# A change to a kernel

A Trainium2 kernel in raw Bass. Each change is traced through the code before it is run; then its result is given, and at the end why.

## The inputs

The reference program's inputs, by name, type and shape:

~~~text
x: float32 [8, 256, 256]
ctx_1024: float32 [8, 77, 256]
fside_BxS2_0: float32 [8, 77]
mask_BxS2_bk0: bool [8, 77]
g_xattn: float32 [4]
g_ffn: float32 [4]
L0_xattn_Wq: float32 [256, 256]
L0_xattn_bq: float32 [256]
L0_xattn_Wk: float32 [256, 256]
L0_xattn_bk: float32 [256]
L0_xattn_Wv: float32 [256, 256]
L0_xattn_bv: float32 [256]
L0_ffn_gate_w: float32 [8, 256]
L0_ffn_gate_bias: float32 [8]
L0_ffn_w1: float32 [8, 256, 256]
L0_ffn_w3: float32 [8, 256, 256]
L0_ffn_w2: float32 [8, 256, 256]
L0_ffn_sw1: float32 [512, 256]
L0_ffn_sw3: float32 [512, 256]
L0_ffn_sw2: float32 [256, 512]
L1_xattn_Wq: float32 [256, 256]
L1_xattn_Wk: float32 [256, 256]
L1_xattn_Wv: float32 [256, 256]
L1_xattn_Wo: float32 [256, 256]
L1_ffn_centroids: float32 [8, 256]
L1_ffn_ln_g: float32 [8, 256]
L1_ffn_ln_b: float32 [8, 256]
L1_ffn_w1: float32 [8, 256, 1024]
L1_ffn_b1: float32 [8, 1024]
L1_ffn_w2: float32 [8, 1024, 256]
L1_ffn_b2: float32 [8, 256]
L2_xattn_ln_x_g: float32 [256]
L2_xattn_ln_x_b: float32 [256]
L2_xattn_ln_l_g: float32 [256]
L2_xattn_ln_l_b: float32 [256]
L2_xattn_q_gamma: float32 [64]
L2_xattn_k_gamma: float32 [64]
L2_xattn_W_q: float32 [256, 256]
L2_xattn_W_kv: float32 [256, 512]
L2_xattn_W_out: float32 [256, 256]
L2_xattn_b_out: float32 [256]
L2_ffn_Ws1: float32 [256, 128]
L2_ffn_Ws2: float32 [128, 256]
L2_ffn_W1: float32 [8, 256, 128]
L2_ffn_W2: float32 [8, 128, 256]
L2_ffn_Wr: float32 [256, 8]
L3_xattn_Wq: float32 [256, 256]
L3_xattn_bq: float32 [256]
L3_xattn_Wkv: float32 [256, 512]
L3_xattn_bkv: float32 [512]
L3_xattn_Wp: float32 [256, 256]
L3_xattn_bp: float32 [256]
L3_ffn_Wg: float32 [256, 8]
L3_ffn_bg: float32 [8]
L3_ffn_We: float32 [8, 256, 256]
L3_ffn_be: float32 [8, 256]
~~~

## The kernel

This version passes the check below. Parts that the changes do not touch are left out, as marked.

~~~python
from contextlib import ExitStack
import concourse.bass as bass
import numpy as np
from concourse import mybir
F32 = mybir.dt.float32
BF16 = mybir.dt.bfloat16
I32 = mybir.dt.int32
U8 = mybir.dt.uint8
ALU = mybir.AluOpType
ACT = mybir.ActivationFunctionType
AX_X = mybir.AxisListType.X
P = 128
BATCH, SEQ, DIM = 8, 256, 256
TOKENS = BATCH * SEQ
TILES = TOKENS // P
TPB = SEQ // P
KD = DIM // P
KEYS = 77
CTX = BATCH * KEYS
EXPERTS = 8
LN_EPS = 1e-5
ROOM = 4608
def wait(eng, sem, value):
    if isinstance(value, int) and value <= 0:
        return
    eng.wait_ge(sem, value)
# ... lines 27 to 55 left out
        sb = self.sb
# ... lines 57 to 60 left out
        self.powers = sb("powers", [P, 5], F32)
        self.keep = sb("keep", [P, TILES, DIM], F32)
        self.bank = ctx.enter_context(nc.psum_tensor("bank", [P, 8, 512], F32))
# ... lines 64 to 66 left out
        self.logits = Logits(self)
# ... lines 68 to 73 left out
    def sb(self, name, shape, dt):
        return self.ctx.enter_context(self.nc.sbuf_tensor(name, shape, dt))
class Logits:
# ... lines 77 to 83 stand in the diff
            last = pe.matmul(self.out[:, t * EXPERTS:(t + 1) * EXPERTS], self.chip.xnT[:, k, t * P:(t + 1) * P],
                             self.weights[:, k, :], start=(k == 0), stop=(k == KD - 1))
        return last
    def some(self, pe, n, norm):
        for _ in range(n):
            pe.wait_ge(norm.copied, self.taken + 1)
            self.tile(pe)
# ... lines 91 to 97 left out
        self.chip, self.nc, self.name, self.ctx = chip, chip.nc, name, ctx
    def sb(self, name, shape, dt=F32):
        return self.ctx.enter_context(self.nc.sbuf_tensor(f"{self.name}_{name}", shape, dt))
# ... lines 101 to 108 left out
    def sb(self, name, shape, dt=F32):
        words = int(np.prod(shape[1:])) // (2 if dt == BF16 else 1)
        for n, area in enumerate(self.areas):
            at = self.used[n]
            if at + words <= area.shape[1]:
                self.used[n] += words
                room = area[0:shape[0], at:at + words]
                if dt != F32:
                    room = room.bitcast(dt)
                axes = ["a", "b", "c"][:len(shape) - 1]
                return room.rearrange(f"p ({' '.join(axes)}) -> p {' '.join(axes)}", **dict(zip(axes, shape[1:])))
        return super().sb(name, shape, dt)
class Moments:
# ... lines 122 to 128 left out
    def statistics(self, dve, tiles, x):
        for t, u in tiles:
            dve.bn_stats(self.stats[:, u, :], nth(x, t)).then_inc(self.stats_done, 1)
        wait_apart(dve, self.stats_done, tiles[-1][0] + 1, self.passed)
        for t, u in tiles:
            dve.bn_aggr(self.mv[:, u, :], self.stats[:, u, :]).then_inc(self.ready, 1)
class Normed:
    def __init__(self, st, name, moments, again=False):
        self.constants, self.moments, self.again = st.chip.powers, moments, again
# ... lines 138 to 144 left out
        at = slice(u, u + n)
# ... lines 146 to 156 left out
    def apply(self, dve, t, u, rows, out):
        dve.wait_ge(self.rstd_ready, t + 1)
        dve.tensor_scalar(out, rows, self.moments.mv[:, u, 0:1], self.rstd[:, u:u + 1], ALU.subtract,
                          ALU.mult).then_inc(self.normed, 1)
class NextNorm:
    def __init__(self, st, banks, keep=None, keep_again=None, affine=None, share=None, depth=2):
        self.chip, self.banks, self.depth = st.chip, banks, depth
        self.keep, self.keep_again, self.affine, self.share = keep, keep_again, affine, share
        self.xn = st.sb("xn", [P, depth, DIM])
        self.x_updated = st.sem("x_updated")
        self.transposed = st.sem("xn_transposed")
        self.copied = st.sem("xnT_copied")
# ... lines 169 to 177 left out
    def vector_stats(self, dve, *tiles):
        wait_apart(dve, self.x_updated, tiles[-1][0] + 1, self.moments.passed)
        self.moments.statistics(dve, tiles, self.chip.x)
    def vector_apply(self, dve, t, u):
        before = t - self.depth + 1
        wait(dve, self.transposed, before)
        if self.keep is not None:
            wait(dve, self.kept, before)
        if self.share is not None:
            wait(dve, self.shared, before)
        self.main.apply(dve, t, u, nth(self.chip.x, t), self.xn[:, u, :])
# ... lines 189 to 194 stand in the diff
            dve.scalar_tensor_tensor(out=nth(self.chip.x, t), in0=self.xn[:, u, :], scalar=self.share,
                                     in1=nth(self.chip.x, t), op0=ALU.mult, op1=ALU.add).then_inc(self.shared, 1)
# ... lines 197 to 210 left out
    def tensor(self, pe, t, u):
        pe.wait_ge(self.main.normed, t + 1)
        wait(pe, self.copied, t - len(self.banks) + 1)
        for k in range(KD):
            last = pe.transpose(self.banks[u % len(self.banks)][:, k * P:(k + 1) * P], self.xn[:, u, k * P:(k + 1) * P],
                                self.chip.ident[:, :])
        last.then_inc(self.transposed, 1)
    def scalar(self, act, t, u):
# ... lines 219 to 222 left out
        bank = self.banks[u % len(self.banks)]
        if self.affine is None:
            act.activation(self.chip.xnT[:, :, span(t, P)],
                           bank[:, 0:DIM].rearrange("p (k n) -> p k n", k=KD),
                           ACT.Copy).then_inc(self.copied, 1)
        else:
# ... lines 229 to 231 left out
            last.then_inc(self.copied, 1)
class AllTiles:
    def __init__(self, norm):
        self.norm, self.per = norm, norm.depth // 2
# ... lines 236 to 238 left out
    def vector(self, dve, before=lambda g: None):
# ... lines 240 to 246 left out
    def gpsimd(self, pool):
        for g in range(self.groups):
            self.norm.gpsimd(pool, *self.group(g)[0], self.per)
    def tensor(self, pe, tiles=range(TILES)):
        for t in tiles:
            self.norm.tensor(pe, t, t % self.norm.depth)
    def scalar(self, act, tiles=range(TILES)):
        for t in tiles:
            self.norm.scalar(act, t, t % self.norm.depth)
# ... lines 256 to 261 stand in the diff
        room = self.chip.room[0:parts, self.at:self.at + n]
        self.at += n
        assert self.at <= ROOM
        if len(shape) == 2:
            room = room.rearrange("p (k n) -> p k n", k=shape[0])
        if dram is not None:
            self.copy(room, dram)
        return room
# ... lines 270 to 278 left out
    def tensor_values(self, pe):
        pass
# ... lines 281 to 284 left out
    def vector_values(self, dve):
# ... lines 286 to 291 stand in the diff
        slots = scratch.rows.rearrange("(p r) d -> p (r d)", p=P)
# ... lines 293 to 309 left out
        st = Stage(chip, "begin", ctx)
        norm = NextNorm(st, [chip.bank[:, n, :] for n in (6, 7)], depth=8)
# ... lines 312 to 361 left out
class ContextOfOneHead(Loads):
# ... lines 363 to 370 left out
        st = Stage(chip, "l0kv", ctx)
        self.kT, self.v = st.sb("kT", [P, KD, CTX]), st.sb("v", [KEYS, BATCH, DIM])
        self.kT_projected, self.kT_ready = st.sem("kT_projected"), st.sem("kT_ready")
        self.v_projected, self.v_ready = st.sem("v_projected"), st.sem("v_ready")
        self.groups = [(m, h) for m in range(KD) for h in range(2)]
        self.k_bank, self.v_bank = [chip.bank[:, n, :] for n in range(4)], [chip.bank[:, n, :] for n in (4, 5)]
# ... lines 377 to 385 left out
    def tensor_values(self, pe):
        for b in range(BATCH):
            wait(pe, self.v_ready, b - 1)
            for k in range(KD):
                last = pe.matmul(self.v_bank[b % 2][0:KEYS, 0:DIM], self.chip.ctxT[:, k, b * KEYS:(b + 1) * KEYS],
                                 self.w["Wv"][:, k, :], start=(k == 0), stop=(k == KD - 1))
            last.then_inc(self.v_projected, 1)
# ... lines 393 to 398 left out
    def vector_values(self, dve):
        self.ready(dve)
        for b in range(BATCH):
            dve.wait_ge(self.v_projected, b + 1)
            dve.tensor_tensor(self.v[:, b, :], self.v_bank[b % 2][0:KEYS, 0:DIM], self.bv[:, :],
                              ALU.add).then_inc(self.v_ready, 1)
def single_head_attention(chip, given, feed):
    nc = chip.nc
    with ExitStack() as ctx:
        st = Stage(chip, "l0x", ctx)
        bank = chip.bank
        s_bank = [bank[:, 0, :], bank[:, 1, :]]
        p_bank = [bank[:, 2, :], bank[:, 3, :]]
        o_bank = [bank[:, 4, :], bank[:, 5, :]]
        q_bank = bank[:, 6, :]
        norm = NextNorm(st, [bank[:, 7, :]], keep=chip.keep)
# ... lines 415 to 424 left out
        q_ready = st.sem("q_ready")
        scores_ready = st.sem("scores_ready")
        max_ready = st.sem("max_ready")
        probs_ready = st.sem("probs_ready")
# ... lines 429 to 444 left out
            def project_q(b):
                for m in range(KD):
                    for k in range(KD):
                        last = pe.matmul(q_bank[:, m * SEQ:(m + 1) * SEQ], w["Wq"][:, k, m * P:(m + 1) * P],
                                         chip.xnT[:, k, span(b, SEQ)], start=(k == 0), stop=(k == KD - 1))
                last.then_inc(q_projected, 1)
# ... lines 451 to 526 left out
        def _(dve):
# ... lines 528 to 535 left out
            def batch(b, ahead):
# ... lines 537 to 549 left out
                for u in range(TPB):
# ... lines 551 to 553 left out
                    dve.scalar_tensor_tensor(out=nth(chip.x, t), in0=o_bank[u][:, 0:DIM], scalar=scale[:, u:u + 1],
                                             in1=nth(chip.x, t), op0=ALU.mult, op1=ALU.add).then_inc(norm.x_updated, 1)
# ... lines 556 to 567 left out
HEADS, HEAD = 16, 16
# ... lines 569 to 572 left out
class HeadsAhead(Loads):
    HALF = CTX // 2
    def __init__(self, chip, a, layer):
# ... lines 576 to 581 stand in the diff
        self.parity, self.part_rows, self.bias_marks = marks[:, 0:2], marks[:, 2:6], marks[:, 6:9]
        if self.key_bias:
            self.bias = self.place(a["key_bias"].partition_broadcast(P), CTX)
# ... lines 585 to 591 left out
        if self.key_bias:
            self.bias_rows = self.place(None, CTX // 2).bitcast(BF16)
# ... lines 594 to 600 stand in the diff
        self.q0_projected, self.q0_ready = sem("q0_projected"), sem("q0_ready")
        self.v_projected, self.v_ready = sem("v_projected"), sem("v_ready")
# ... lines 603 to 611 left out
        self.values = room
        self.v_pairs = room.rearrange("p (g r n) -> p g r n", r=2, n=2 * HEAD)
    def value_of(self, b, h):
        at = (b * HEADS + h) * 2 * HEAD
        return self.values[:, at:at + 2 * HEAD]
    def gpsimd_values(self, pool):
        for r in range(2):
            pool.memset(self.v_pairs[:, :, r, HEAD * (1 - r):HEAD * (2 - r)], 0.0).then_inc(self.v_cleared, 1)
# ... lines 620 to 639 left out
        bias, rows = self.bias, self.bias_rows
# ... lines 641 to 643 left out
        chain = Chain(dve, self.bias_ready)
# ... lines 645 to 649 left out
        chain(dve.scalar_tensor_tensor(out=rows, in0=mid[:, :], scalar=marks[1], in1=rows, op0=ALU.mult, op1=ALU.add))
        chain(dve.tensor_tensor(bias, bias, mid[:, :], ALU.subtract))
        chain(dve.scalar_tensor_tensor(out=rows, in0=bias, scalar=marks[2], in1=rows, op0=ALU.mult, op1=ALU.add))
    def tensor_queries(self, pe, norm):
        pe.wait_ge(norm.copied, TPB)
        pe.wait_ge(self.kT_ready, 2 * KD)
        if self.values_ahead:
            pe.wait_ge(self.v_ready, BATCH // 2 - 1)
# ... lines 658 to 662 left out
    def scalar_queries(self, act):
        act.wait_ge(self.q0_projected, 1)
        for m in range(KD):
            act.activation(self.qT[:, m, :], self.ring[0][:, m * SEQ:(m + 1) * SEQ], ACT.Identity,
                           bias=0.0 if self.key_bias else self.bq[:, m:m + 1]).then_inc(self.q0_ready, 1)
    def tensor_values(self, pe, twos):
# ... lines 669 to 678 stand in the diff
    def vector_values(self, dve, twos):
        for n in twos:
            dve.wait_ge(self.v_cleared, 2)
# ... lines 682 to 688 stand in the diff
                    bias = self.bv.rearrange("p (g r d) -> p g r d", r=2, d=HEAD)[:, :, r, :]
                    for i in range(2):
                        of = slice(i * HEADS // 2, (i + 1) * HEADS // 2)
                        last = dve.tensor_tensor(out[:, of, :], rows[:, of, :], bias, ALU.add)
            last.then_inc(self.v_ready, 1)
def multi_head_attention(chip, given, layer, gate, norm_args, feed, clear=None, areas=()):
    nc = chip.nc
    key_bias = given.key_bias
    with ExitStack() as ctx:
        st = LentStage(chip, f"l{layer}x", ctx, areas)
        bank = chip.bank
        s_banks = bank[:, 0:QUARTERS, :]
        o_bank = [bank[:, 4 + c, 0:SEQ] for c in range(KD)]
        sum_bank = [bank[:, 4 + c, SEQ:2 * SEQ] for c in range(KD)]
        q_bank = bank[:, 6, :]
        y_bank = [q_bank[:, u * DIM:(u + 1) * DIM] for u in range(TPB)]
        n_bank, m_bank = bank[:, 7, 0:SEQ], bank[:, 7, SEQ:2 * SEQ]
        norm = NextNorm(st, [n_bank], **norm_args(st))
# ... lines 707 to 709 left out
            given.place_values(st.sb("values", [KEYS, BATCH * HEADS * 2 * HEAD]))
# ... lines 711 to 716 left out
        partsT = st.sb("max_partsT", [P, SEQ], BF16)
        takers = st.sb("max_takers", [P, 4, KEYS], BF16)
# ... lines 719 to 725 stand in the diff
        else:
            bq, bo = given.bq, given.bo
        given.start()
        consts_ready, parts_cleared, out_bias_ready = st.sem("consts_ready"), st.sem("parts_cleared"), st.sem("out_bias_ready")
        keys_spread, q_projected, q_ready = st.sem("keys_spread"), st.sem("q_projected"), st.sem("q_ready")
        found, max_ready = st.sem("scores_found"), st.sem("max_ready")
        high_ready, parts_ready = st.sem("max_high_ready"), st.sem("max_parts_ready")
        parts_turned, partsT_ready = st.sem("max_parts_turned"), st.sem("max_partsT_ready")
        shifted, probs_ready, attended = st.sem("shifted"), st.sem("probs_ready"), st.sem("attended")
# ... lines 735 to 741 stand in the diff
            if clearing is not None:
# ... lines 743 to 746 left out
                clearing.finish(sp)
# ... lines 748 to 755 stand in the diff
                                         chip.xnT[:, k, span(b, SEQ)], start=(k == 0), stop=(k == KD - 1))
                last.then_inc(q_projected, 1)
            def find(b, u):
                if u == 0:
                    wait(pe, q_ready, b)
                    pe.wait_ge(keys_spread, KD * b + KD)
                    wait(pe, probs_ready, KD * (b - 1) + 1)
                else:
                    pe.wait_ge(max_ready, TPB * b + 1)
                for c in range(KD):
# ... lines 766 to 769 left out
                    if key_bias:
                        for j, rows in enumerate(quarters):
                            last = pe.matmul(bank[:, j, at], ones[rows, :],
                                             bias_rows[rows, span(b, KEYS)].unsqueeze(1).to_broadcast([QUARTER, 2, KEYS]),
                                             start=False, stop=True)
# ... lines 775 to 786 stand in the diff
                    pe.wait_ge(max_ready, TPB * (b + 1) + TPB)
                else:
                    pe.wait_ge(probs_ready, KD * b + 1)
# ... lines 790 to 797 left out
                last.then_inc(shifted, 1)
# ... lines 799 to 804 stand in the diff
                                  probsT[:, c, span(2 * j + r, SEQ)], start=(r == 0), stop=(r == 1))
                for r in range(2):
                    for j, rows in enumerate(quarters):
                        last = pe.matmul(sum_bank[c][rows, :], summing[:, r, :],
                                         probsT[:, c, span(2 * j + r, SEQ)], start=(r == 0), stop=(r == 1))
# ... lines 810 to 845 stand in the diff
                shift(b, 1)
                if ahead >= 1:
# ... lines 848 to 860 stand in the diff
        def _(act):
            def copy_q(b):
                act.wait_ge(q_projected, b)
                wait(act, shifted, KD * (b - 1))
                if key_bias:
                    act.activation(qT[b % 2].rearrange("p k n -> p (k n)"), q_bank, ACT.Copy).then_inc(q_ready, 1)
                else:
# ... lines 868 to 870 left out
                    last.then_inc(q_ready, 1)
            def exponents(b, c):
                act.wait_ge(shifted, KD * b + c + 1)
                wait(act, attended, KD * (b - 1) + c + 1)
                act.activation(probsT[:, c, :].rearrange("p (j n) -> p j n", j=QUARTERS), s_banks[0:KEYS, :, :],
                               ACT.Exp, scale=HEAD ** -0.5,
                               bias=given.bias_columns[:, b:b + 1] if key_bias else 0.0).then_inc(probs_ready, 1)
            copy_q(1)
# ... lines 879 to 905 stand in the diff
                    dve.tensor_scalar(bo[:, :], bo[:, :], chip.gate[:, gate:gate + 1], None,
                                      ALU.mult).then_inc(out_bias_ready, 1)
            def maximum(b, u):
                dve.wait_ge(found, TPB * b + u + 1)
                wait(dve, parts_ready, b)
                dve.tensor_reduce(neg_max[:, u, :].rearrange("p (j n) -> p j n", j=QUARTERS),
                                  s_banks[:, :, 0:KD * PAIR].rearrange("p j (n k) -> p j n k", k=KEYS),
                                  AX_X, ALU.max, negate=True).then_inc(max_ready, 1)
            def copy_max(b):
                dve.wait_ge(parts_turned, b + 1)
                wait(dve, shifted, KD * b)
                dve.tensor_copy(partsT[:, :], m_bank).then_inc(partsT_ready, 1)
            def normalise(b, c):
                n = KD * b + c
                dve.wait_ge(attended, n + 1)
# ... lines 921 to 928 stand in the diff
                    dve.wait_ge(x_biased, TPB * b + TPB)
                for u in range(TPB):
                    t = TPB * b + u
                    dve.scalar_tensor_tensor(out=nth(chip.x, t), in0=y_bank[u], scalar=chip.gate[:, gate:gate + 1],
# ... lines 933 to 970 stand in the diff
                wait(pool, shifted, KD * (b - key_slots + 1))
                for c in range(KD):
                    pool.tensor_tensor(keys[:, b % key_slots, span(c, PAIR)].rearrange("p (r k) -> p r k", r=2),
                                       kT[:, c, span(b, KEYS)].unsqueeze(1).to_broadcast([P, 2, KEYS]),
                                       given.parity.unsqueeze(2).to_broadcast([P, 2, KEYS]),
                                       ALU.mult).then_inc(keys_spread, 1)
            def split_max(b):
                pool.wait_ge(max_ready, TPB * b + TPB)
                wait(pool, parts_turned, b)
                places = parts[:, :, :].rearrange("p u (j s) -> p (u j) s", j=QUARTERS)[:, :, 0:4 * PARTS_OF_MAX].rearrange(
                    "p j (n w) -> p j n w", w=PARTS_OF_MAX)
                high, rest = (places[:, :, :, n:n + 1].rearrange("p j n w -> p j (n w)") for n in range(PARTS_OF_MAX))
                negated = neg_max[:, :, :].rearrange("p u (j n) -> p (u j) n", j=QUARTERS)
# ... lines 984 to 999 stand in the diff
                        pool.tensor_tensor(nth(chip.x, t), nth(chip.x, t), bo[:, :], ALU.add).then_inc(x_biased, 1)
# ... lines 1001 to 1014 stand in the diff
RMS_EPS = 1e-8
V_SLOTS = 4
# ... lines 1017 to 1031 left out
def latent_attention(chip, given):
    nc = chip.nc
    gate, both = 2, 2 * DIM
    with ExitStack() as ctx:
        st = Stage(chip, "l2x", ctx)
        bank = chip.bank
        s_bank = [bank[:, 0, :], bank[:, 1, :]]
        p_bank = [bank[:, 2, :], bank[:, 3, :]]
        o_bank, q_bank, y_bank, n_bank = (bank[:, n, :] for n in (4, 5, 6, 7))
        norm = NextNorm(st, [n_bank])
# ... lines 1042 to 1068 left out
        inverse = st.sb("inverse", [P, TPB * L2_HEADS])
        mixedT = st.sb("mixedT", [P, KD, SEQ])
        sem = st.sem
        loaded, loads, consts_ready = given.loaded, given.start(), sem("consts_ready")
# ... lines 1073 to 1083 left out
        scores_ready, max_ready, probs_ready = sem("scores_ready"), sem("max_ready"), sem("probs_ready")
# ... lines 1085 to 1088 left out
        out_ready, x_biased = sem("out_ready"), sem("x_biased")
        SH = TPB * L2_HEADS
        PAIRS = SH // 2
        consts = 4
# ... lines 1093 to 1194 left out
            def project_out(b, u):
                t = TPB * b + u
                pe.wait_ge(mixedT_ready, b + 1)
                wait(pe, norm.x_updated, t)
                for k in range(KD):
                    last = pe.matmul(y_bank[:, 0:DIM], mixedT[:, k, u * P:(u + 1) * P], w_out[:, k, :],
                                     start=(k == 0), stop=(k == KD - 1))
                last.then_inc(out_ready, 1)
# ... lines 1203 to 1462 left out
            def maximum(b, s):
                dve.wait_ge(scores_ready, SH * b + s + 1)
                wait(dve, probs_ready, SH * b + s + 1 - SH)
                dve.tensor_reduce(neg_max[:, s:s + 1], s_bank[s % 2][:, 0:L2_KEYS], AX_X, ALU.max,
                                  negate=True).then_inc(max_ready, 1)
# ... lines 1468 to 1559 left out
            def normalise(b, i):
                pool.wait_ge(sums_inverted, PAIRS * b + i + 1)
                for s in (2 * i, 2 * i + 1):
                    pool.tensor_tensor(probs[:, s, :], probs[:, s, :], inverse[:, s:s + 1].to_broadcast([P, L2_KEYS]),
                                       ALU.mult).then_inc(probs_normed, 1)
# ... lines 1565 to 1607 left out
    def __init__(self, st, dram, high, low, chunk, name="", smalls=None):
# ... lines 1609 to 1652 left out
def relu_square_experts(chip, a, ahead):
    nc = chip.nc
    gate = 4 + 2
    with ExitStack() as ctx:
        st = Stage(chip, "l2f", ctx)
        bank = chip.bank
        norm = NextNorm(st, [bank[:, n, :] for n in (6, 7)], depth=8)
        sb, sem = st.sb, st.sem
        ws1, ws2 = sb("Ws1", [P, KD, P]), sb("Ws2", [P, DIM])
        order, ones = sb("order", [P, EXPERTS]), sb("ones", [P, P])
        logits, rest, work = (sb(n, [P, TILES, EXPERTS]) for n in ("logits", "rest", "work"))
# ... lines 1664 to 1673 left out
        hidden_ready, relu_ready, squared, out_ready = (sem(n) for n in (
# ... lines 1675 to 1685 left out
        with nc.Block() as block:
# ... lines 1687 to 1776 left out
            def _(dve):
                chain = Chain(dve, chained)
# ... lines 1779 to 1785 stand in the diff
                chain(dve.scalar_tensor_tensor(out=rest[:, :, :], in0=first[:, :, :], scalar=-HIDE, in1=logits[:, :, :],
# ... lines 1787 to 1799 left out
                def body():
                    def expert(e):
                        for n in range(blocks):
# ... lines 1803 to 1805 left out
                            for j in range(per):
                                t = n * per + j
                                dve.wait_ge(y_ready, TILES * e + t + 1)
                                share = prob[:, t, e:e + 1] if isinstance(e, int) else prob[:, t, bass.ds(e, 1)]
# ... lines 1810 to 1833 left out
STACK = 72
# ... lines 1835 to 1845 left out
def linear_experts(chip, a, high, low, smalls, out):
    nc = chip.nc
    gate = 4 + 3
    with ExitStack() as ctx:
        st = Stage(chip, "l3f", ctx)
        bank = chip.bank
        sb, sem = st.sb, st.sem
# ... lines 1853 to 1855 left out
        gates, rest, work = (sb(n, [P, TILES, EXPERTS]) for n in ("gates", "rest", "work"))
# ... lines 1857 to 1860 left out
        share, stack = sb("share", [P, 2, EXPERTS]), sb("stack", [P, 2, STACK])
# ... lines 1862 to 1911 left out
        def _(act):
# ... lines 1913 to 1925 left out
            def copy_share(t, u):
                wait(act, added, EXPERTS * (t - 1))
                act.activation(share[:, u, :], nth(gates, t), ACT.Copy).then_inc(share_ready, 1)
# ... lines 1929 to 1933 left out
            act.activation(gates_high[:, :, :], gates[:, :, :], ACT.Copy).then_inc(gates_high_ready, 1)
# ... lines 1935 to 1952 left out
        def _(dve):
            chain = Chain(dve, chained)
            dve.wait_ge(x_high_ready, 1)
            dve.tensor_tensor(x_low[:, :, 0:2 * P], chip.xnT[:, :, 0:2 * P], x_high[:, :, 0:2 * P],
# ... lines 1957 to 1963 stand in the diff
            dve.sem_inc(exp_wanted, 1)
# ... lines 1965 to 2021 left out
class Scratch:
    def __init__(self, nc, name, slots):
        self.tiles = slots // P
        self.rows = nc.dram_tensor(f"{name}_rows", [slots, DIM], F32, kind="Internal").ap()
# ... lines 2026 to 2031 left out
        sb, sem = st.sb, st.sem
# ... lines 2033 to 2036 left out
        self.earlier, self.ones = sb("earlier", [P, P], BF16), sb("ones", [P, P], BF16)
        self.starts = sb("starts", [P, TILES])
        self.before = sb("before", [P, EXPERTS, EXPERTS])
# ... lines 2040 to 2044 left out
        self.place = sb("place", [P, TILES, EXPERTS])
# ... lines 2046 to 2062 left out
    def tensor(self, pe, rank_bank, count_bank):
        pe.wait_ge(self.chosen_ready, 1)
        every = self.chosen[:, :, :].rearrange("p t e -> p (t e)")
        width = TILES * EXPERTS
        pe.matmul(rank_bank[:, 0:width], self.earlier[:, :], every, start=True, stop=False)
        for s in range(1, TILES):
            pe.matmul(rank_bank[:, s * EXPERTS:width], self.ones[:, :], every[:, 0:width - s * EXPERTS],
                      start=False, stop=(s == TILES - 1))
        pe.matmul(count_bank[:, 0:EXPERTS], self.ones[:, :], self.sum_parts[:, :], start=True,
                  stop=True).then_inc(self.ranked, 1)
# ... lines 2073 to 2134 left out
        self.chip, self.weights, self.half_gate = st.chip, weights, half_gate
        self.bank = st.chip.bank
# ... lines 2137 to 2144 left out
        self.out_ready, self.out_free = st.sem("s_out_ready"), st.sem("s_out_free")
# ... lines 2146 to 2180 left out
    def scalar(self, act, n, s):
        for c in range(self.CHUNKS):
            m = self.CHUNKS * n + c
            act.wait_ge(self.h_ready, m + 1)
            wait(act, self.gated, m - 1)
            act.activation(self.squash[:, c % 2, :], self.bank[:, c, 0:self.WIDTH], ACT.Tanh,
                           scale=0.5).then_inc(self.squashed, 1)
            act.wait_ge(self.hidden_ready, m + 1)
            if c == 0:
                act.wait_ge(self.out_ready, self.TILES_EACH * (n - 1) + self.LEAD)
            act.activation(self.hidden_high[:, s, c, :], self.hidden[:, c % 2, :], ACT.Copy).then_inc(self.high_ready, 1)
# ... lines 2192 to 2218 left out
def silu_experts(chip, a, weights, ahead):
    nc = chip.nc
    gate = 4 + 0
    with ExitStack() as ctx:
        st = Stage(chip, "l0f", ctx)
        bank = chip.bank
        sb, sem = st.sb, st.sem
# ... lines 2226 to 2241 left out
        with nc.Block() as block:
# ... lines 2243 to 2251 left out
            def _(pe):
                chip.logits.rest(pe, logits_ready)
                pe.sem_inc(shared.out_ready, shared.LEAD)
# ... lines 2255 to 2274 left out
            def _(dve):
# ... lines 2276 to 2278 left out
                shared.low_x(dve, 0, 0)
# ... lines 2280 to 2286 stand in the diff
                dve.wait_ge(exp_ready, 1)
# ... lines 2288 to 2393 left out
    def __init__(self, st, split, width, slots, room=None):
# ... lines 2395 to 2397 left out
        self.copied = [st.sem(f"placed{q}") for q in range(slots)]
# ... lines 2399 to 2409 left out
        self.columns, self.rows = columns, rows
# ... lines 2411 to 2424 left out
    def __init__(self, st, scratch, turn_bank, n, expert_of, packed_of, room=None, constants=None, behind=1):
        self.chip, self.scratch, self.turn_bank, self.n, self.behind = st.chip, scratch, turn_bank, n, behind
        self.groups = -(-n // self.AHEAD)
        self.expert_of, self.constants, self.packed_of = expert_of, constants, packed_of
        sb, sem = st.sb, st.sem
        if room is None:
            room = sb("room", [P, 2 * self.AHEAD, DIM])
        self.rows, self.y = room[:, 0:self.AHEAD, :], room[:, self.AHEAD:2 * self.AHEAD, :]
        self.high, self.low = (sb(nm, [P, 2, KD, P], BF16) for nm in ("xT_high", "xT_low"))
        self.rows_loaded = [sem(f"rows_loaded{u}") for u in range(self.AHEAD)]
        self.turned, self.high_ready, self.low_ready = sem("turned"), sem("xT_high_ready"), sem("xT_low_ready")
# ... lines 2436 to 2448 left out
        at = self.expert_of[0:1, j:j + 1] if isinstance(j, int) else self.expert_of[0:1, bass.ds(j, 1)]
        return eng.value_load(at, min_val=0, max_val=EXPERTS - 1)
    def experts(self, engine, j, n):
        at = self.expert_of[0:1, j:j + n] if isinstance(j, int) else self.expert_of[0:1, bass.ds(j, n)]
        _, values = self.chip.nc.values_load_multi_w_load_instructions(
            at, engines=[engine], min_val=0, max_val=EXPERTS - 1,
            skip_runtime_bounds_check_because="the sort counts up to EXPERTS - 1 at most")
# ... lines 2456 to 2585 left out
def combine(chip, name, ahead, sort, scratch, weight, norm_args, shared=None, left=(), areas=()):
    with ExitStack() as inner:
        st = LentStage(chip, name, inner, areas)
        groups = 4
        per = TILES // groups
        norm = NextNorm(st, [chip.bank[:, n, :] for n in (6, 7)], depth=2 * per, **norm_args)
# ... lines 2592 to 2676 left out
def relu_experts(chip, a, weights, split_before, ahead):
    nc = chip.nc
    gate = 4 + 1
    with ExitStack() as ctx:
        st = Stage(chip, "l1f", ctx)
        bank = chip.bank
        sb, sem = st.sb, st.sem
# ... lines 2684 to 2691 left out
        nearness, work, mask = (sb(n, [P, TILES, EXPERTS]) for n in ("nearness", "work", "mask"))
# ... lines 2693 to 2717 left out
        with nc.Block() as block:
# ... lines 2719 to 2745 left out
            def _(dve):
# ... lines 2747 to 2753 stand in the diff
                pick_largest(dve, chain, nearness, order, mask, work, column)
# ... lines 2755 to 2844 left out
        st = Stage(chip, "l0", ctx)
# ... lines 2846 to 2854 left out
        st = Stage(chip, "l1", ctx)
# ... lines 2856 to 2873 left out
        st = Stage(chip, "l3", ctx)
# ... lines 2875 to 2892 left out
        chip = Chip(nc, ctx)
        chip.out = out
        chip.scratch = [Scratch(nc, "l0", slot_tiles(2) * P), Scratch(nc, "l1", slot_tiles(1) * P)]
        first = ctx.enter_context(ExitStack())
        given = attention_loads(chip, a, 0, first)
# ... lines 2898 to 2979 left out
~~~

## The check

Each version is built for the chip and then run in the instruction-level simulator with its race detector on. The run must end, and the outputs must be finite and agree with the reference within bounds. A version can fail by a data race, a semaphore race, a deadlock, NaN or inf, wrong values, a read of memory that it has not written, or a refusal by the build. The simulator fills memory that was never written with NaN and refuses most reads of bytes that still belong to an earlier tile.

## Change 1, to the kernel above

~~~diff
--- before.py
+++ after.py
@@ -77,7 +77,9 @@
     def __init__(self, chip):
         self.chip, self.taken = chip, 0
         self.weights = chip.sb("gate_weights", [P, KD, EXPERTS], F32)
-        self.out = chip.bank[:, 0, 0:TILES * EXPERTS]
+        self.place(0, 0)
+    def place(self, n, at):
+        self.out = self.chip.bank[:, n, at:at + TILES * EXPERTS]
     def tile(self, pe):
         t, self.taken = self.taken, self.taken + 1
         for k in range(KD):
@@ -189,6 +191,7 @@
     def vector_apply_again(self, dve, t, u):
         if self.keep_again is not None:
             self.twice.apply(dve, t, u, nth(self.chip.x, t), nth(self.keep_again, t))
+    def vector_share(self, dve, t, u):
         if self.share is not None:
             dve.wait_ge(self.main.normed, t + 1)
             dve.wait_ge(self.twice.normed, t + 1)
@@ -256,6 +259,7 @@
 class Loads:
     def __init__(self, chip, name):
         self.chip, self.at, self.copies = chip, 0, []
+        self.logits_at = 0, 0
         self.loaded = chip.nc.alloc_semaphore(name=f"{name}_loaded")
     def place(self, dram, *shape, parts=P):
         n = int(np.prod(shape))
@@ -286,6 +290,7 @@
         pass
     def start(self):
         self.chip.finished.append(self.loaded)
+        self.chip.logits.place(*self.logits_at)
         return len(self.copies)
 class Clearing:
     def __init__(self, st, scratch, strips, part=0, parts=1):
@@ -576,6 +581,7 @@
         super().__init__(chip, f"l{layer}x")
         pre = f"L{layer}_xattn_"
         self.layer, self.key_bias = layer, layer == 1
+        self.logits_at = 7, SEQ
         self.values_ahead = layer == 3
         self.w = {n: self.weights(a[pre + n]) for n in ("Wk", "Wv", "Wq", "Wo")}
         marks = self.place(a["row_marks"], 9)
@@ -594,7 +600,7 @@
         if self.values_ahead:
             self.place_values(chip.keep[0:KEYS, :, :].rearrange("p t d -> p (t d)"))
         self.ring = [chip.bank[:, n, :] for n in ((2, 3) if self.key_bias else (4, 5))]
-        self.v_bank = [chip.bank[0:KEYS, n, :] for n in (4, 5)]
+        self.v_bank = [chip.bank[0:KEYS, n, :] for n in ((4, 5, 4, 5) if self.values_ahead else (4, 5, 6, 6))]
         self.sems = []
         sem = self.sem
         self.kT_projected, self.kT_ready = sem("kT_projected"), sem("kT_ready")
@@ -669,10 +675,11 @@
         for n in twos:
             if n == 0:
                 pe.wait_ge(self.kT_ready, 2 * KD)
-            wait(pe, self.v_ready, n - 1)
+            if self.values_ahead:
+                wait(pe, self.v_ready, n - 1)
             for b in (2 * n, 2 * n + 1):
                 for k in range(KD):
-                    last = pe.matmul(self.v_bank[n % 2][:, b % 2 * DIM:(b % 2 + 1) * DIM],
+                    last = pe.matmul(self.v_bank[n][:, b % 2 * DIM:(b % 2 + 1) * DIM],
                                      self.chip.ctxT[:, k, b * KEYS:(b + 1) * KEYS],
                                      self.w["Wv"][:, k, :], start=(k == 0), stop=(k == KD - 1))
             last.then_inc(self.v_projected, 1)
@@ -682,7 +689,7 @@
             dve.wait_ge(self.v_projected, n + 1)
             for r in range(2):
                 out = self.v_pairs[:, n * HEADS:(n + 1) * HEADS, r, r * HEAD:(r + 1) * HEAD]
-                rows = self.v_bank[n % 2].rearrange("p (g r d) -> p g r d", r=2, d=HEAD)[:, :, r, :]
+                rows = self.v_bank[n].rearrange("p (g r d) -> p g r d", r=2, d=HEAD)[:, :, r, :]
                 if self.key_bias:
                     last = dve.tensor_copy(out, rows)
                 else:
@@ -719,7 +726,7 @@
         ident = st.sb("ident_bf16", [P, P], BF16)
         summing = st.sb("summing", [KEYS, 2, QUARTER])
         inverse = st.sb("inverse", [P, SEQ])
-        mixedT = st.sb("mixedT", [P, KD, SEQ])
+        mixedT = [st.sb(f"mixedT{n}", [P, KD, SEQ]) for n in range(2)]
         if key_bias:
             bias_rows = given.bias_rows
             ones = st.sb("ones", [P, P], BF16)
@@ -735,7 +742,7 @@
         inverse_done, mixed_ready = st.sem("inverse_done"), st.sem("mixed_ready")
         out_ready, x_biased = st.sem("out_ready"), st.sem("x_biased")
         quarters = [slice(QUARTER * j, QUARTER * (j + 1)) for j in range(QUARTERS)]
-        consts = 4
+        consts = 5 + key_bias
         block = ctx.enter_context(nc.Block())
         @block.sync
         def _(sp):
@@ -748,8 +755,10 @@
         @block.tensor
         def _(pe):
             def project_q(b):
-                wait(pe, norm.x_updated, TPB * (b - 2))
+                wait(pe, norm.x_updated, TPB * (b - 3))
                 wait(pe, q_ready, b - 1)
+                if not given.values_ahead and b in (2, 3):
+                    pe.wait_ge(given.v_ready, b + 1)
                 for m in range(KD):
                     for k in range(KD):
                         last = pe.matmul(q_bank[:, m * SEQ:(m + 1) * SEQ], w["Wq"][:, k, m * P:(m + 1) * P],
@@ -775,12 +784,14 @@
                 last.then_inc(found, 1)
             def turn_max(b):
                 pe.wait_ge(parts_ready, b + 1)
-                wait(pe, norm.copied, TPB * (b - 2))
+                wait(pe, norm.copied, TPB * (b - 3))
                 for u in range(TPB):
                     last = pe.matmul(m_bank[:, u * P:(u + 1) * P], parts[:, u, :], ident[:, :], start=True, stop=True)
                 last.then_inc(parts_turned, 1)
             def shift(b, c):
                 if c == 0:
+                    if b == 0:
+                        pe.wait_ge(consts_ready, consts)
                     pe.wait_ge(partsT_ready, b + 1)
                     wait(pe, probs_ready, KD * b)
                 elif b + 1 < BATCH:
@@ -799,6 +810,8 @@
             def attend(b, c):
                 pe.wait_ge(probs_ready, KD * b + c + 1)
                 wait(pe, mixed_ready, KD * (b - 1) + c + 1)
+                if not given.values_ahead:
+                    pe.wait_ge(given.v_ready, max(b // 2, c) + 1)
                 for r in range(2):
                     for j, rows in enumerate(quarters):
                         pe.matmul(o_bank[c][rows, :], given.value_of(b, c * CHUNK_HEADS + 2 * j + r),
@@ -810,36 +823,42 @@
                 last.then_inc(attended, 1)
             def project_out(b):
                 pe.wait_ge(mixed_ready, KD * b + KD)
-                wait(pe, q_ready, min(b + 2, BATCH - 1))
+                wait(pe, q_ready, min(b + 3, BATCH - 1))
+                wait(pe, norm.x_updated, TPB * b)
                 for u in range(TPB):
                     for k in range(KD):
-                        last = pe.matmul(y_bank[u], mixedT[:, k, u * P:(u + 1) * P], w["Wo"][:, k, :],
+                        last = pe.matmul(y_bank[u], mixedT[b % 2][:, k, u * P:(u + 1) * P], w["Wo"][:, k, :],
                                          start=(k == 0), stop=(k == KD - 1))
                 last.then_inc(out_ready, 1)
+            def values(n):
+                if not given.values_ahead:
+                    given.tensor_values(pe, [n])
+            if key_bias:
+                pe.wait_ge(consts_ready, 1)
+            find(0, 0)
+            values(0)
+            find(0, 1)
+            project_q(1)
             pe.wait_ge(consts_ready, consts)
-            find(0, 0)
-            project_q(1)
-            find(0, 1)
-            if not given.values_ahead:
-                given.tensor_values(pe, range(2))
             turn_max(0)
-            if not given.values_ahead:
-                given.tensor_values(pe, range(2, 4))
-                pe.wait_ge(given.v_ready, BATCH // 2)
-            pe.wait_ge(max_ready, TPB)
             for b in range(BATCH):
                 ahead = BATCH - 1 - b
                 shift(b, 0)
-                if b >= 1:
+                if b == 0:
+                    values(1)
+                else:
                     attend(b - 1, 1)
-                if b >= 2:
-                    norm.tensor(pe, TPB * (b - 2), 0)
+                if b >= 3:
+                    norm.tensor(pe, TPB * (b - 3), 0)
                 if ahead >= 1:
                     find(b + 1, 0)
-                if b >= 1:
-                    project_out(b - 1)
-                if b >= 2:
-                    norm.tensor(pe, TPB * (b - 2) + 1, 1)
+                if b < 2:
+                    wait(pe, q_ready, b + 1)
+                    values(b + 2)
+                else:
+                    project_out(b - 2)
+                if b >= 3:
+                    norm.tensor(pe, TPB * (b - 3) + 1, 1)
                 if ahead >= 1:
                     find(b + 1, 1)
                 attend(b, 0)
@@ -848,13 +867,19 @@
                     turn_max(b + 1)
                 if ahead >= 2:
                     project_q(b + 2)
+                elif ahead == 1:
+                    pe.wait_ge(partsT_ready, BATCH)
+                    chip.logits.some(pe, 4, norm)
+            chip.logits.some(pe, 4, norm)
+            project_out(BATCH - 2)
+            norm.tensor(pe, TILES - 3 * TPB, 0)
             attend(BATCH - 1, 1)
-            pe.wait_ge(probs_ready, KD * BATCH)
-            norm.tensor(pe, TILES - 2 * TPB, 0)
-            chip.logits.some(pe, 2, norm)
+            norm.tensor(pe, TILES - 3 * TPB + 1, 1)
+            chip.logits.some(pe, 3, norm)
             project_out(BATCH - 1)
-            norm.tensor(pe, TILES - 2 * TPB + 1, 1)
-            chip.logits.some(pe, TILES - TPB - 2, norm)
+            for u in range(TPB):
+                norm.tensor(pe, TILES - 2 * TPB + u, u)
+            chip.logits.some(pe, 3, norm)
             for u in range(TPB):
                 norm.tensor(pe, TILES - TPB + u, u)
         @block.scalar
@@ -879,27 +904,27 @@
             for b in range(BATCH):
                 exponents(b, 0)
                 for u in range(TPB):
-                    if b >= 2:
-                        norm.scalar(act, TPB * (b - 2) + u, u)
+                    if b >= 3:
+                        norm.scalar(act, TPB * (b - 3) + u, u)
                     feed.high(act, b, u)
                 exponents(b, 1)
                 if b + 2 < BATCH:
                     copy_q(b + 2)
-            for u in range(TPB):
-                norm.scalar(act, TILES - 2 * TPB + u, u)
-            for u in range(TPB):
-                norm.scalar(act, TILES - TPB + u, u)
+            for t in range(TILES - 3 * TPB, TILES):
+                norm.scalar(act, t, t % TPB)
         @block.vector
         def _(dve):
             def constants():
+                if key_bias:
+                    dve.memset(ones[:, :], 1.0).then_inc(consts_ready, 1)
                 dve.memset(summing[:, :, :], 0.0).then_inc(consts_ready, 1)
                 dve.tensor_copy(ident[:, :], chip.ident[:, :]).then_inc(consts_ready, 1)
-                dve.tensor_copy(takers[:, :, :], given.part_rows.unsqueeze(2).to_broadcast([P, 4, KEYS]))
-                if key_bias:
-                    dve.memset(ones[:, :], 1.0)
-                dve.wait_ge(consts_ready, 2)
+                dve.tensor_copy(takers[:, :, :], given.part_rows.unsqueeze(2).to_broadcast([P, 4, KEYS])).then_inc(
+                    consts_ready, 1)
+                dve.wait_ge(consts_ready, consts - 2)
                 for r in range(2):
                     dve.memset(summing[:, r, r * HEAD:(r + 1) * HEAD], 1.0).then_inc(consts_ready, 1)
+            def slower_constants():
                 if clearing is not None:
                     clearing.vector(dve)
                 if not key_bias:
@@ -921,8 +946,8 @@
                 wait(dve, mixed_ready, n)
                 dve.reciprocal(inverse[:, :], sum_bank[c]).then_inc(inverse_done, 1)
                 dve.wait_ge(inverse_done, n + 1)
-                wait(dve, out_ready, b)
-                dve.tensor_tensor(mixedT[:, c, :], o_bank[c], inverse[:, :], ALU.mult).then_inc(mixed_ready, 1)
+                wait(dve, out_ready, b - 1)
+                dve.tensor_tensor(mixedT[b % 2][:, c, :], o_bank[c], inverse[:, :], ALU.mult).then_inc(mixed_ready, 1)
             def update_batch(b):
                 dve.wait_ge(out_ready, b + 1)
                 if not key_bias:
@@ -933,38 +958,75 @@
                                              in1=nth(chip.x, t), op0=ALU.mult, op1=ALU.add).then_inc(norm.x_updated, 1)
             def statistics(b):
                 norm.vector_stats(dve, *((TPB * b + u, u) for u in range(TPB)))
-            def apply(b):
+            def apply(b, u):
+                norm.vector_apply(dve, TPB * b + u, u)
+            def again(b, u):
+                norm.vector_apply_again(dve, TPB * b + u, u)
+            def share(b):
                 for u in range(TPB):
-                    norm.vector_apply(dve, TPB * b + u, u)
-                    norm.vector_apply_again(dve, TPB * b + u, u)
+                    norm.vector_share(dve, TPB * b + u, u)
+            def values(n):
+                if not given.values_ahead:
+                    given.vector_values(dve, [n])
             constants()
-            for u in range(TPB):
-                maximum(0, u)
-            if not given.values_ahead:
-                given.vector_values(dve, range(2))
+            maximum(0, 0)
+            values(0)
+            maximum(0, 1)
             copy_max(0)
-            if not given.values_ahead:
-                given.vector_values(dve, range(2, 4))
+            slower_constants()
             for b in range(BATCH):
-                if b >= 2:
-                    apply(b - 2)
-                if b >= 1:
-                    normalise(b - 1, 1)
+                if b == 0:
+                    values(1)
+                else:
+                    normalise(b - 1, 0)
+                if b >= 3:
+                    apply(b - 3, 0)
+                    if key_bias:
+                        apply(b - 3, 1)
                 if b + 1 < BATCH:
-                    for u in range(TPB):
-                        maximum(b + 1, u)
-                if b >= 1:
-                    update_batch(b - 1)
-                normalise(b, 0)
+                    maximum(b + 1, 0)
+                if b >= 3:
+                    if key_bias:
+                        again(b - 3, 0)
+                    else:
+                        apply(b - 3, 1)
+                if b + 1 < BATCH:
+                    maximum(b + 1, 1)
+                if b < 2:
+                    values(b + 2)
+                else:
+                    update_batch(b - 2)
+                if b >= 3 and key_bias:
+                    again(b - 3, 1)
+                if b >= 2 and not key_bias:
+                    statistics(b - 2)
                 if b + 1 < BATCH:
                     copy_max(b + 1)
                 if b >= 1:
-                    statistics(b - 1)
-            apply(BATCH - 2)
-            normalise(BATCH - 1, 1)
-            update_batch(BATCH - 1)
-            statistics(BATCH - 1)
-            apply(BATCH - 1)
+                    normalise(b - 1, 1)
+                if b >= 2 and key_bias:
+                    statistics(b - 2)
+                if b >= 3:
+                    share(b - 3)
+            last = BATCH - 1
+            normalise(last, 0)
+            for u in range(TPB):
+                apply(last - 2, u)
+                again(last - 2, u)
+            update_batch(last - 1)
+            statistics(last - 1)
+            normalise(last, 1)
+            share(last - 2)
+            for u in range(TPB):
+                apply(last - 1, u)
+                again(last - 1, u)
+            update_batch(last)
+            statistics(last)
+            share(last - 1)
+            for u in range(TPB):
+                apply(last, u)
+                again(last, u)
+            share(last)
         @block.gpsimd
         def _(pool):
             def spread_keys(b):
@@ -984,16 +1046,24 @@
                 pool.tensor_copy(high, negated).then_inc(high_ready, 1)
                 pool.wait_ge(high_ready, b + 1)
                 pool.tensor_tensor(rest, negated, high, ALU.subtract).then_inc(parts_ready, 1)
+            def powers(b):
+                if key_bias:
+                    for u in range(TPB):
+                        norm.gpsimd(pool, TPB * b + u, u)
+                else:
+                    norm.gpsimd(pool, TPB * b, 0, TPB)
             spread_keys(0)
             pool.memset(parts[:, :, :], 0.0).then_inc(parts_cleared, 1)
-            spread_keys(1)
             if not given.values_ahead:
                 given.gpsimd_values(pool)
+            pool.wait_ge(parts_cleared, 1)
+            spread_keys(1)
+            split_max(0)
             if not key_bias:
                 pool.wait_ge(out_bias_ready, 1)
-            pool.wait_ge(parts_cleared, 1)
-            split_max(0)
             for b in range(BATCH):
+                if b + 2 < BATCH:
+                    spread_keys(b + 2)
                 if not key_bias:
                     for u in range(TPB):
                         t = TPB * b + u
@@ -1001,14 +1071,11 @@
                 feed.low(pool, b, 0)
                 if b + 1 < BATCH:
                     split_max(b + 1)
-                if b + 2 < BATCH:
-                    spread_keys(b + 2)
                 feed.low(pool, b, 1)
-                if b >= 1:
-                    for u in range(TPB):
-                        norm.gpsimd(pool, TPB * (b - 1) + u, u)
-            for u in range(TPB):
-                norm.gpsimd(pool, TILES - TPB + u, u)
+                if b >= 2:
+                    powers(b - 2)
+            for b in range(BATCH - 2, BATCH):
+                powers(b)
 L2_HEADS, L2_HEAD = 4, 64
 L2_KEYS = KEYS + SEQ
 MASKED = -1e30
@@ -1779,7 +1846,7 @@
                 chain(dve.memset(ones[:, :], 1.0))
                 dve.wait_ge(loaded, 48)
                 dve.wait_ge(logits_ready, 1)
-                chain(dve.tensor_copy(logits[:, :, :], bank[:, 0, 0:TILES * EXPERTS].rearrange(
+                chain(dve.tensor_copy(logits[:, :, :], chip.logits.out.rearrange(
                     "p (t e) -> p t e", t=TILES)))
                 pick_largest(dve, chain, logits, order, first, work, column)
                 chain(dve.tensor_reduce(top[:, :], logits[:, :, :], AX_X, ALU.max))
@@ -1957,7 +2024,7 @@
                               ALU.subtract).then_inc(x_split, 1)
             dve.wait_ge(loaded, 16 * loads)
             dve.wait_ge(logits_ready, 1)
-            chain(dve.tensor_tensor(gates[:, :, :], bank[:, 0, 0:TILES * EXPERTS].rearrange(
+            chain(dve.tensor_tensor(gates[:, :, :], chip.logits.out.rearrange(
                 "p (t e) -> p t e", t=TILES), tall(bg), ALU.add))
             chain(dve.tensor_reduce(column[:, :], gates[:, :, :], AX_X, ALU.max))
             chain(dve.tensor_tensor(gates[:, :, :], gates[:, :, :], wide(column), ALU.subtract))
@@ -2280,7 +2347,7 @@
                 shared.low_x(dve, 1, 1)
                 dve.wait_ge(loaded, 32)
                 dve.wait_ge(logits_ready, 1)
-                logits = bank[:, 0, 0:TILES * EXPERTS].rearrange("p (t e) -> p t e", t=TILES)
+                logits = chip.logits.out.rearrange("p (t e) -> p t e", t=TILES)
                 chain(dve.tensor_reduce(column[:, :], logits, AX_X, ALU.max))
                 chain(dve.tensor_tensor(scores[:, :, :], logits, wide(column), ALU.subtract))
                 dve.sem_inc(exp_wanted, 1)
@@ -2747,7 +2814,7 @@
                 chain = Chain(dve, chained)
                 dve.wait_ge(loaded, 16)
                 dve.wait_ge(logits_ready, 1)
-                chain(dve.tensor_copy(nearness[:, :, :], bank[:, 0, 0:TILES * EXPERTS].rearrange(
+                chain(dve.tensor_copy(nearness[:, :, :], chip.logits.out.rearrange(
                     "p (t e) -> p t e", t=TILES)))
                 chain(dve.tensor_reduce(weight[:, :], nearness[:, :, :], AX_X, ALU.max))
                 dve.sem_inc(tanh_wanted, 1)
~~~

### Trace

1. The hunks in order:
 - `Logits.place(n, at)` makes the logits' bank and column movable. `vector_share` is split from `vector_apply_again`. `Loads.logits_at` defaults to (0, 0), and `start` applies it.
 - `HeadsAhead.logits_at = 7, SEQ`. `v_bank` becomes (4, 5, 6, 6) for layer 1, and values are made one pair `n` at a time.
 - `mixedT` gets two slots. `consts` becomes 5 + key_bias.
 - `project_q`, `turn_max`, `shift`, `attend` and `project_out` change waits. The PE, ACT, DVE and Pool loops run the norm three batches behind instead of two.
 - `constants` is split, with `slower_constants` later. Pool spreads keys earlier and gets `powers`.
 - The four expert readers use `chip.logits.out`.

2. Constants. Layer 1 increments for ones, summing, ident and takers, then two more memsets: 6 = `5 + key_bias`. Layer 3 gives 5. `dve.wait_ge(consts_ready, consts - 2)` asks for 4 or 3, which are the increments already issued. PE waits for 1 before `find(0, 0)`, and ones is the first memset. The full count is awaited before `turn_max(0)`, which first reads ident. This closes.

3. Values, layer 1 (`values_ahead` false). `values(0)` goes to bank 4, `values(1)` to bank 5, `values(2)` and `values(3)` to bank 6, which is `q_bank`. Is q still being read there? `values(2)` at b=0 follows `wait(pe, q_ready, 1)`, so `copy_q(1)` is done. `project_q(2)` then waits for v_ready 3. `values(3)` at b=1 waits for q_ready 2, and `project_q(3)` waits for v_ready 4. `attend(0, 0)` waits for v_ready 1, `attend(0, 1)` for 2, `attend(4, 0)` for 3 and `attend(6, 0)` for 4. Each covers both the values and the bank that DVE was reading.

4. First trip, deadlock. PE: find(0,0), values(0), find(0,1) needing max_ready 1. DVE: maximum(0,0), values(0) needing v_projected 1 and v_cleared 2, maximum(0,1). Pool: keys 0, parts memset, value clears, keys 1, `split_max(0)` needing max_ready 2. Then parts_ready 1 frees `turn_max(0)`, parts_turned 1 frees `copy_max(0)`, and `shift(0, 0)` runs. In layer 3 Pool waits for `out_bias_ready` only after `split_max(0)`, while DVE reaches `slower_constants` after `copy_max(0)`. No cycle. `spread_keys(2)` may wait for shifted, depending on the unseen `key_slots`; with two slots it needs shifted 2, and `shift(0, 1)` needs max_ready 4, which needs parts_ready 1 only. That is met as well.

5. Middle trip b=4. PE: shift(4,0), attend(3,1), norm.tensor(2), find(5,0), project_out(2), norm.tensor(3), find(5,1), attend(4,0). DVE: normalise(3,0), apply(1,0), maximum(5,0), apply(1,1), maximum(5,1), update_batch(2). `project_out(2)` needs mixed_ready 6, from normalise(2,1) of the preceding trip, and x_updated 4, from update_batch(1). norm.tensor(3) needs normed 4, issued before maximum(5,1). Every awaited instruction precedes the waiter's partner, so no cycle appears.

6. `mixedT[b % 2]`: normalise(b) waits for out_ready b-1, so project_out(b-2) has read that slot. `q_bank` against `y_bank`: project_out(2) waits for q_ready 5, the last projection issued. `project_q(6)` at the end of b=4 waits for x_updated 6, so update_batch(2) has read y. Closed.

7. Norm slots. `statistics(b-2)` rewrites mv after apply and again of b-3 on the same queue, and `share(b-3)` precedes the next apply. In layer 1 `again(b-3, 1)` comes before `statistics(b-2)`. Nothing is lost there.

8. The logits' new bytes are bank 7, columns 256:384, inside `m_bank`. Does PE overwrite maxima? At b=6, `turn_max(7)` has run and `pe.wait_ge(partsT_ready, BATCH)` puts copy_max(7) before the first logits. Same bytes: closed. Accumulation: the k=0 and k=1 matmuls of one tile are adjacent, so a start flag from a transpose cannot fall between them.

9. Bank 7 also holds `n_bank`, columns 0:256, which ACT reads in `norm.scalar`. The Trainium skill's PSUM page says a TensorE write and a ScalarE read in one bank and quadrant collide even at disjoint columns, and should be guarded by bank. Who orders logits writes against that ACT read? At b=6, `turn_max(7)` waits for copied 8 and norm.tensor has issued tiles 0..7, so the first four logits are safe. That wait has exactly the bank-guard purpose, since `m_bank` and `n_bank` share no bytes.

10. After the loop, norm.tensor(8) and (9) have been issued in b=7. `chip.logits.some(pe, 4, norm)` does tiles 4..7, each with `pe.wait_ge(norm.copied, self.taken + 1)`, at most copied 8. Between transpose 9 and these matmuls stand attend(7,0), with probs_ready 15 and mixed_ready 13, and shift(7,1), with probs_ready 15. ACT issues exponents(7,0), which gives 15, before norm.scalar(8) and (9). None of these waits covers ACT's read of tile 9, copied 10.

11. Next: `norm.tensor(pe, TILES - 3 * TPB + 1, 1)` is tile 11. Immediately after it, `logits.some(pe, 3, norm)` handles tiles 8, 9 and 10, waiting for copied 9, 10 and 11. Tile 11's transpose itself waited for copied 11, so all three waits are already met. Its completion frees ACT to read `n_bank`, while PE starts matmuls into bank 7 at once. Copied 12 is not awaited. The same recurs after tile 13: tile 11's logits need only copied 12 while ACT may read tile 13. All 128 partitions are involved, so the quadrants coincide.

12. The previous placement was bank 0, outside bank 7, so these waits only had to cover the xnT data. The expert readers follow `chip.logits.out` consistently; other bank 7 use in those stages is left out.

13. Weighing: the schedules, slots and value banks close, and no deadlock or wrong count is found. The open place is bank 7, where PE's logits writes and ACT's copies of tiles 9, 11 and 13 are unordered, with tile 11 nearly simultaneous. The forecast is a PSUM bank conflict. The remaining doubt is whether the check flags accesses at disjoint columns of one bank.

Verdict before the run: it fails with a data race (chance of passing: 30 in 100).

### Result

The version failed with a data race.

~~~text
PsumBankConflict: PSUM bank conflict (core 0): PE WRITE(bank) and the earlier Activation READ(bank) both use PSUM bank 7, partitions 0-31, and nothing orders them: the earlier instruction is Activation instruction #360 and engine PE is only synchronized with Activation instructions through #358.
Prior Instruction I-7809 : ACT Activation wait:S[l1x_xn_transposed]>=10 out=[dt.float32@xnT_set+1152:[[4096, 128], [2048, 2], [1, 128]]] in=[dt.float32@bank_set+3584:[[4096, 128], [1, 256]], 0, 1, 0] func=ActivationFunctionType.Copy  update:S[l1x_xnT_copied]++1
Current Instruction I-7609 :  PE Matmult wait:S[l1x_xnT_copied]>=5 out=[dt.float32@bank_set+3872:[[4096, 128], [1, 8]]] in=[dt.float32@gate_weights_set:[[16, 128], [1, 8]], dt.float32@xnT_set+512:[[4096, 128], [1, 128]]] start_tensor_calc=True stop_tensor_calc=False tile_size=(128, 128) tile_position=(0, 0) 
~~~

## Trying a fix

Steps 10 and 11 found it. Offset 3872 is bank 7, column 288, the logits of tile 4, guarded by PE's wait for l1x_xnT_copied>=5. ACT's read at 3584 is tile 9's copy. PE needs copied 10, 12 and 14 before its three closing bursts.

~~~diff
--- before.py
+++ after.py
@@ -871,4 +871,5 @@
                     pe.wait_ge(partsT_ready, BATCH)
                     chip.logits.some(pe, 4, norm)
+            pe.wait_ge(norm.copied, TILES - 3 * TPB)
             chip.logits.some(pe, 4, norm)
             project_out(BATCH - 2)
@@ -876,8 +877,10 @@
             attend(BATCH - 1, 1)
             norm.tensor(pe, TILES - 3 * TPB + 1, 1)
+            pe.wait_ge(norm.copied, TILES - 2 * TPB)
             chip.logits.some(pe, 3, norm)
             project_out(BATCH - 1)
             for u in range(TPB):
                 norm.tensor(pe, TILES - 2 * TPB + u, u)
+            pe.wait_ge(norm.copied, TILES - TPB)
             chip.logits.some(pe, 3, norm)
             for u in range(TPB):
~~~

Each closing burst now starts only after ACT has copied every tile transposed so far: 10, 12 and 14. The transposes that feed those counts are already queued on PE, so no cycle arises, and later ACT reads wait for transposes queued behind the logits. The burst at b=6 already has copied 8. The risk left is a second fault hidden so far, most likely another use of bank 7 in the expert stages, whose code is largely left out. Chance of passing: 77 in 100.

The patched version passed the check.

The run bears out the cause and, with the three waits, shows no second fault; the patched version was not run on a chip. The patch cures the fault: 10, 12 and 14 are the numbers of tiles transposed by then, and a guard by bank needs that many. It gives up the overlap of the closing logits with ACT's copies out of bank 7. No run tested the second and third waits alone. The placement in bank 7 stays.

## Why change 1 failed

The rule in the message is that a TensorE write and a ScalarE read use one bank and quadrant, even at disjoint columns, and nothing orders them; the Trainium skill's PSUM page says that the two at the same time collide even at disjoint columns. The page measured `PSUM_COLLISION` and mostly wrong data in the colliding read, so on a chip ACT's copy of tile 9 could come out wrong, with that error raised, if the two overlap in time (not run there).

Before the change the logits lay in bank 0, and `pe.wait_ge(probs_ready, KD * BATCH)` put them after ACT's last read of the scores there.

The trace in hindsight. Step 10 decided it, and its pair is the reported one. Step 11's later cases, tiles 11 and 13, are real in the printed waits but not in the message; the patched version covers them too.

Four statements are inexact. Step 1 has Pool's loop go from two batches behind to three, but the diff moves it from `b - 1` to `b - 2`, which is one to two; DVE's `statistics` makes the same move, and its `apply`, with `again` and `share`, goes to three. Step 5 gives DVE's order as layer 3 has it; in layer 1 both `apply(1, 0)` and `apply(1, 1)` stand before `maximum(5, 0)`, so normed 4 still comes before `maximum(5, 1)`. Step 4 says that max_ready 4 "needs parts_ready 1 only", but `maximum(1, 1)` also waits for found 4; `find(1, 1)` stands before `shift(0, 1)` on PE, so the conclusion holds. Step 1 also says "Pool spreads keys earlier": `spread_keys(b + 2)` moves earlier, but `spread_keys(1)` moves later, behind `gpsimd_values`. Nothing in the finding rests on these.

The first result settles step 13's doubt: the check does flag disjoint columns of one bank. Step 4 leaned on an unseen `key_slots`, and step 12 left other bank 7 use in the expert stages open; the patched version passed with both as they stand.

To carry over. When a PSUM output moves into a bank that another engine still reads or writes, check the order for the whole bank in the quadrants that both use: the waits together must keep the matmul apart from every access of that engine there, on any column, and not just cover the data that the matmul consumes.
